# A change to a kernel

A Trainium2 kernel in Tile. Each change is traced through the code before it is run; then its result is given, and at the end why.

## The reference

~~~python
import numpy as np
import jax
import jax.numpy as jnp
def _softmax(x, axis=-1):
    return jax.nn.softmax(x, axis=axis)
def _gelu(x):
    return jax.nn.gelu(x, approximate=True)
def _silu(x):
    return jax.nn.silu(x)
def _sigmoid(x):
    return jax.nn.sigmoid(x)
def _layernorm(x, axis=-1, eps=1e-5):
    m = jnp.mean(x, axis=axis, keepdims=True)
    v = jnp.var(x, axis=axis, keepdims=True)
    return (x - m) / jnp.sqrt(v + eps)
def _scatter_add(tgt, idx, src, axis=0):
    return tgt.at[idx].add(src)
def _segment_sum(src, seg, n):
    return jax.ops.segment_sum(src, seg, n)
kernel_name = 'mk_adj_resnorm_d1_adj_512_30ed13'
def setup_inputs(seed: int = 0):
    np.random.seed(seed)
    _w = jnp.asarray
    def _rec_inputs():
        import jax
        import jax.numpy as jnp
        _gk = jax.random.key(seed)
        x = -0.0002928 + 1 * jax.random.normal(jax.random.fold_in(_gk, 1), (4096, 512), jnp.float32)
        _w = (1.0 + jnp.arange(4096, dtype=jnp.float32)) ** -0.5
        _w = _w / _w.mean()
        _pij = jnp.clip(0.00390625 * _w[:, None] * _w[None, :], 0.0, 1.0)
        _a = jax.random.uniform(jax.random.fold_in(_gk, 2), (4096, 4096)) < _pij
        _a = jnp.logical_or(_a, jnp.eye(4096, dtype=bool))
        _af = _a.astype(jnp.float32)
        _af = _af * jax.random.uniform(jax.random.fold_in(_gk, 3), (4096, 4096), jnp.float32, 0.05, 1e+09)
        adj = _af
        return x, adj
    x, adj = _rec_inputs()
    def _L0_gnn_setup():
        import jax, jax.numpy as jnp
        import numpy as np
        N_HEADS = 4
        N_HIDDEN = 512
        SLOPE = 0.01
        NEG = -1000000000.0
        key = jax.random.key(seed)
        k1, k2, k3, k4 = jax.random.split(key, 4)
        N, F_IN = (8192, 512)
        h = jax.random.normal(k1, (N, F_IN), dtype=jnp.float32)
        W = jax.random.normal(k2, (F_IN, N_HIDDEN * N_HEADS), dtype=jnp.float32) * 0.05
        a = jax.random.normal(k3, (N_HEADS, 2 * N_HIDDEN, 1), dtype=jnp.float32) * 0.05
        adj_mat = jnp.where(jax.random.uniform(k4, (N, N)) < 0.01, 0.0, NEG).astype(jnp.float32)
        return {'h': h, 'adj_mat': adj_mat, 'W': W, 'a': a}
    _L0_gnn_all = _L0_gnn_setup()
    _L0_gnn_in = {k: v for k, v in _L0_gnn_all.items() if k in ('W', 'a', )}
    del _L0_gnn_all
    return {
        "x": x,
        "adj": adj,
        "L0_gnn_W": _L0_gnn_in["W"],
        "L0_gnn_a": _L0_gnn_in["a"],
    }
def reference(x, adj, L0_gnn_W, L0_gnn_a):
    import jax
    import jax.numpy as jnp
    def _L0_gnn_ref(h, adj_mat, W, a):
        import jax, jax.numpy as jnp
        import numpy as np
        N_HEADS = 4
        N_HIDDEN = 512
        SLOPE = 0.01
        NEG = -1000000000.0
        N = h.shape[0]
        ht = (h @ W).reshape(N, N_HEADS, N_HIDDEN).transpose(1, 0, 2)
        a_src = a[:, :N_HIDDEN, 0]
        a_dst = a[:, N_HIDDEN:, 0]
        src = jnp.einsum('hnd,hd->hn', ht, a_src)
        dst = jnp.einsum('hnd,hd->hn', ht, a_dst)
        e = jax.nn.leaky_relu(src[:, :, None] + dst[:, None, :], SLOPE) + adj_mat[None]
        att = jax.nn.softmax(e, axis=-1)
        h_prime = jnp.einsum('hij,hjd->hid', att, ht)
        return h_prime.mean(axis=0)
    x = _layernorm(x + _L0_gnn_ref(x, adj, L0_gnn_W, L0_gnn_a), axis=-1)
    return x
~~~

## The kernel

This version passes the check below.

~~~python
from contextlib import ExitStack
import concourse.bass as bass
import concourse.tile as tile
from concourse import mybir
from concourse.bass import ds, ts
from concourse.masks import make_identity
from concourse._compat import with_exitstack
F32 = mybir.dt.float32
U32 = mybir.dt.uint32
I32 = mybir.dt.int32
AF = mybir.ActivationFunctionType
OP = mybir.AluOpType
AX = mybir.AxisListType
SLOPE = 0.01
EPS = 1e-5
LOWEST = -3.4028234663852886e38
HINTED = tuple(getattr(mybir.EngineType, name) for name in ("PE", "Activation", "DVE", "Pool"))
P = 128
C = 512
E = 32
E_EARLY = 16
E_LAST = 64
EARLY = 18
LAST = 4
@with_exitstack
def gat_resnorm_kernel(
    ctx: ExitStack,
    tc: tile.TileContext,
    x: bass.AP,
    adj: bass.AP,
    W: bass.AP,
    a: bass.AP,
    out: bass.AP,
):
    nc = tc.nc
    N, D = x.shape
    H = a.shape[0]
    KB = D // P
    NB = N // P
    ctx.enter_context(tc.manual_schedule())
    keep = ctx.enter_context(tc.tile_pool(name="keep", bufs=1))
    ident = keep.tile([P, P], F32, name="ident")
    v = keep.tile([P, KB, 2 * H], F32, name="v")
    n_bad = keep.tile([1, NB], I32, name="n_bad")
    any_bad = keep.tile([1, 1], I32, name="any_bad")
    leading_rows(tc, x, adj, W, a, out, ident, v, n_bad, any_bad)
    flag = nc.values_load(any_bad[0:1, 0:1], min_val=0, max_val=N)
    with tc.If(flag > 0, preferred_fallthrough_block=True, label="general"):
        general(tc, x, adj, W, out, ident, v, n_bad)
@with_exitstack
def leading_rows(ctx, tc, x, adj, W, a, out, ident, v, n_bad, any_bad):
    nc = tc.nc
    N, D = x.shape
    H = a.shape[0]
    KB, NB = D // P, N // P
    AHEAD = 5
    Q = 4
    PIECES = 4
    LATE = NB - Q
    BEHIND = LATE - Q
    once = ctx.enter_context(tc.tile_pool(name="once", bufs=1))
    adj_pool = ctx.enter_context(tc.tile_pool(name="adj_pool", bufs=AHEAD + 1))
    y_pool = ctx.enter_context(tc.tile_pool(name="y_pool", bufs=4))
    lead_pool = ctx.enter_context(tc.tile_pool(name="lead_pool", bufs=1))
    LEADS = (8, 8, LAST)
    small = ctx.enter_context(tc.tile_pool(name="small", bufs=5))
    rows = ctx.enter_context(tc.tile_pool(name="rows", bufs=2))
    psum = ctx.enter_context(tc.tile_pool(name="psum", bufs=4, space=bass.MemoryType.PSUM))
    adj_rows = adj.rearrange("(p nb) m -> nb p m", nb=NB)
    spans = ((E_EARLY, 0, EARLY), (E, EARLY, NB - LAST), (E_LAST, NB - LAST, NB))
    adj_segs = {e: adj.rearrange("n (s e) -> (n s) e", e=e) for e, _, _ in spans}
    x_rows = x.rearrange("(p nb) d -> p nb d", nb=NB)
    out_rows = out.rearrange("(p nb) d -> p nb d", nb=NB)
    w_blocks = W.rearrange("(p kb) (h d) -> p (kb h) d", p=P, h=H)
    once.tile([P, 24], F32, name="pad")
    hold = once.tile([P, NB, D], F32, name="hold")
    w_at = NB - KB * H
    w_sum = once.tile([P, KB, D], F32, name="w_sum")
    a_rows = once.tile([2 * H, D], F32, name="a_rows")
    once.tile([P, 32], F32, name="pad_end")
    adj_t = {}
    def pieces(ib):
        return PIECES if ib == NB - 1 else 2 if ib >= LATE else 1
    def load_adj(ib):
        if 0 <= ib < NB:
            t = adj_t[ib] = adj_pool.tile([P, N], F32, name="adj_t")
            n = pieces(ib)
            for k in range(n):
                nc.sync.dma_start(t[:, ts(k, N // n)], adj_rows[ib][:, ts(k, N // n)])
    def load_x(lo, n):
        nc.sync.dma_start(hold[:, ds(lo, n), :], x_rows[:, ds(lo, n), :])
    def load_w(kb, n):
        nc.sync.dma_start(hold[:, ds(w_at + kb * H, n * H), :], w_blocks[:, ds(kb * H, n * H), :])
    load_adj(0)
    for s in range(2):
        for h in range(0, H, H // 2):
            nc.scalar.dma_start(
                a_rows[ds(s * H + h, H // 2), :], a[ds(h, H // 2), ts(s, D), :].rearrange("h d o -> h (d o)")
            )
    for kb in range(0, KB, 2):
        load_w(kb, 2)
        load_adj(kb // 2 + 1)
    for ib in range(KB // 2 + 1, AHEAD):
        load_adj(ib)
    load_x(0, Q)
    make_identity(nc, ident)
    first = once.tile([P, NB], U32, name="first")
    for e, lo, hi in spans:
        nc.gpsimd.iota(
            first[:, lo:hi], pattern=[[N // e, hi - lo]], base=lo * N // e, channel_multiplier=NB * N // e
        )
    ones = once.tile([P, P], F32, name="ones")
    nc.gpsimd.memset(ones, 1.0)
    width = once.tile([P, len(spans)], U32, name="width")
    for k, (e, _, _) in enumerate(spans):
        nc.gpsimd.iota(width[:, k : k + 1], pattern=[[0, 1]], base=e, channel_multiplier=0)
    power = once.tile([P, 3], F32, name="power")
    nc.gpsimd.memset(power, -0.5)
    eps = once.tile([P, 1], F32, name="eps")
    nc.gpsimd.memset(eps, EPS)
    top = once.tile([P, NB, 8], F32, name="top")
    inner = once.tile([P, NB, 8], F32, name="inner")
    xx = once.tile([P, NB], F32, name="xx")
    nm = once.tile([P, NB], F32, name="nm")
    sd = once.tile([P, NB], F32, name="sd")
    lead_by = once.tile([P, 1], F32, name="lead_by")
    def span_of(ib):
        return next(k for k, (_, lo, hi) in enumerate(spans) if lo <= ib < hi)
    seg_of, at_of, lead_of, y_t, yt_of, o_ps = {}, {}, {}, {}, {}, {}
    def segment_maxima(ib, lo, hi):
        e = spans[span_of(ib)][0]
        if lo == 0:
            seg_of[ib] = small.tile([P, N // e], F32, name=f"seg{e}", bufs=2)
        n = max(pieces(ib), 2)
        for k in range(lo * n // PIECES, hi * n // PIECES):
            nc.vector.tensor_reduce(
                seg_of[ib][:, ts(k, N // e // n)],
                adj_t[ib][:, ts(k, N // n)].rearrange("p (s e) -> p s e", e=e), axis=AX.X, op=OP.max,
            )
    def find_segment(ib):
        seg = seg_of.pop(ib)
        nc.vector.max(out=top[:, ib, :], in_=seg)
        at = at_of[ib] = small.tile([P, 8], U32, name="at")
        nc.vector.max_index(at, top[:, ib, :], seg)
        if ib < NB - 1:
            fetch_segment(ib)
    def fetch_segment(ib):
        at = at_of.pop(ib)
        row = small.tile([P, 1], U32, name="row")
        nc.gpsimd.tensor_tensor(row, at[:, 0:1], first[:, ib : ib + 1], op=OP.add)
        k = span_of(ib)
        e = spans[k][0]
        lead = lead_pool.tile([P, e], F32, name=f"lead{e}", bufs=LEADS[k])
        nc.gpsimd.indirect_dma_start(
            out=lead, out_offset=None, in_=adj_segs[e],
            in_offset=bass.IndirectOffsetOnAxis(ap=row[:, :1], axis=0),
        )
        lead_of[ib] = lead
        if ib < NB - 1:
            start = at_of[ib] = small.tile([P, 1], U32, name="start")
            nc.gpsimd.tensor_tensor(start, at[:, 0:1], width[:, k : k + 1], op=OP.mult)
    def gather_rows(ib, col):
        y = y_t[ib] = y_pool.tile([P, D], F32, name="y")
        nc.gpsimd.indirect_dma_start(
            out=y, out_offset=None, in_=x,
            in_offset=bass.IndirectOffsetOnAxis(ap=col[:, :1], axis=0),
        )
    def find_inner(ib):
        nc.vector.max(out=inner[:, ib, :], in_=lead_of[ib])
    def find_column(ib):
        if ib < BEHIND:
            find_inner(ib)
        within = small.tile([P, 8], U32, name="within")
        nc.vector.max_index(within, top[:, ib, :], lead_of[ib])
        col = small.tile([P, 1], U32, name="col")
        nc.gpsimd.tensor_tensor(col, at_of.pop(ib), within[:, 0:1], op=OP.add)
        gather_rows(ib, col)
    def find_column_in_row(ib):
        col = small.tile([P, 8], U32, name="col")
        nc.vector.max_index(col, top[:, ib, :], adj_t[ib])
        gather_rows(ib, col)
    def turn(ib):
        y = y_t.pop(ib)
        tp = psum.tile([P, KB, P], F32, name="tp", bufs=2)
        for kb in range(KB):
            nc.tensor.transpose(tp[:, kb, :], y[:, ds(kb, P, KB)], ident)
        yt = yt_of[ib] = rows.tile([P, KB, P], F32, name="yt")
        nc.scalar.copy(yt, tp)
    def residual(ib):
        start = ib not in o_ps
        if start:
            o_ps[ib] = psum.tile([P, D], F32, name="o")
        nc.tensor.matmul(o_ps[ib], ident, hold[:, ib, :], start=start, stop=False)
    def products(ib, lo=0, hi=KB):
        start = ib not in o_ps
        if start:
            o_ps[ib] = psum.tile([P, D], F32, name="o")
        for kb in range(lo, hi):
            nc.tensor.matmul(
                o_ps[ib], yt_of[ib][:, kb, :], w_sum[:, kb, :],
                start=(start and kb == 0), stop=(kb == KB - 1),
            )
    def row_norm(ib):
        sq = rows.tile([P, D], F32, name="sq")
        nc.scalar.activation(sq, hold[:, ib, :], AF.Square, accum_out=xx[:, ib : ib + 1])
    def put_by(ib):
        if ib == BEHIND:
            o_ps["by"] = adj_pool.tile([P, N // D, D], F32, name="adj_t")
        nc.scalar.copy(o_ps["by"][:, ib - BEHIND, :], o_ps.pop(ib))
    def add_x(engine, ib):
        o = o_ps[ib] = o_ps["by"][:, ib - BEHIND, :]
        engine.tensor_add(o, o, hold[:, ib, :])
    def stats(ib):
        o, i = o_ps[ib], slice(ib, ib + 1)
        sq = rows.tile([P, D], F32, name="sq")
        nc.scalar.activation(sq, o, AF.Identity, scale=-1.0 / D, accum_out=nm[:, i])
        sq = rows.tile([P, D], F32, name="sq")
        nc.scalar.activation(sq, o, AF.Square, bias=nm[:, i], accum_out=sd[:, i])
    def rstd(i):
        nc.gpsimd.tensor_scalar(sd[:, i], sd[:, i], 1.0 / D, EPS, op0=OP.mult, op1=OP.add)
        nc.gpsimd.tensor_tensor(sd[:, i], sd[:, i], power[:, : i.stop - i.start], op=OP.pow)
        nc.gpsimd.tensor_mul(nm[:, i], nm[:, i], sd[:, i])
    def finish(ib):
        i = slice(ib, ib + 1)
        nc.scalar.activation(hold[:, ib, :], o_ps.pop(ib), AF.Identity, bias=nm[:, i], scale=sd[:, i])
    def residual_in_halves(ib):
        o_ps[ib] = [psum.tile([P, D // 2], F32, name="o") for _ in range(2)]
        for k, o in enumerate(o_ps[ib]):
            nc.tensor.matmul(o, ident, hold[:, ib, ts(k, D // 2)], start=True, stop=False)
    def products_of_half(ib, k):
        for kb in range(KB):
            nc.tensor.matmul(
                o_ps[ib][k], yt_of[ib][:, kb, :], w_sum[:, kb, ts(k, D // 2)],
                start=False, stop=(kb == KB - 1),
            )
    mean_var, rt = {}, {}
    def moments(ib):
        if ib < NB - 1:
            st = small.tile([P, nc.vector.BN_STATS_DIM], F32, name="st", bufs=2)
            nc.vector.bn_stats(st, o_ps[ib])
        else:
            st = halves_st
        mv = mean_var[ib] = small.tile([P, nc.vector.BN_AGGR_DIM], F32, name="mv", bufs=3)
        nc.vector.bn_aggr(mv, st)
        r = rt[ib] = sd[:, ib : ib + 1]
        nc.scalar.activation(r, mv[:, 1:2], AF.Sqrt, bias=eps)
    def factor(ib, shift=False):
        nc.vector.reciprocal(rt[ib], rt[ib])
        if shift:
            nc.vector.scalar_tensor_tensor(
                nm[:, ib : ib + 1], mean_var[ib][:, 0:1], -1.0, rt[ib], op0=OP.mult, op1=OP.mult
            )
    def normalise(ib, o, columns=slice(0, D)):
        nc.vector.tensor_scalar(
            hold[:, ib, columns], o, mean_var[ib][:, 0:1], rt[ib], op0=OP.subtract, op1=OP.mult
        )
    halves_st = once.tile([P, 2, nc.vector.BN_STATS_DIM], F32, name="halves_st")
    def stats_of_half(ib, k):
        nc.vector.bn_stats(halves_st[:, k, :], o_ps[ib][k])
    def finish_in_halves(ib):
        halves, i = o_ps.pop(ib), slice(ib, ib + 1)
        normalise(ib, halves[0], slice(0, D // 2))
        nc.scalar.activation(hold[:, ib, D // 2 :], halves[1], AF.Identity, bias=nm[:, i], scale=sd[:, i])
    def store(queue, lo, n):
        queue.dma_start(out_rows[:, ds(lo, n), :], hold[:, ds(lo, n), :])
    def mean_of_heads(kb):
        o = psum.tile([P, D], F32, name="o")
        for h in range(H):
            nc.tensor.matmul(o, ident, hold[:, w_at + kb * H + h, :], start=(h == 0), stop=(h == H - 1))
        nc.scalar.activation(w_sum[:, kb, :], o, AF.Copy, scale=1.0 / H)
    at_d = once.tile([P, KB, 2 * H], F32, name="at_d")
    vn = once.tile([P, 1], F32, name="vn")
    pv = psum.tile([P, KB, 2 * H], F32, name="pv", bufs=1)
    def turn_a():
        tp = psum.tile([P, KB, P], F32, name="tp", bufs=2)
        for k in range(KB):
            nc.tensor.transpose(tp[:, k, : 2 * H], a_rows[:, ts(k, P)], ident[: 2 * H, : 2 * H])
        nc.scalar.copy(at_d, tp[:, :, : 2 * H])
    def turn_w(kb, h):
        tp = psum.tile([P, KB, P], F32, name="tp", bufs=2)
        for k in range(KB):
            nc.tensor.transpose(tp[:, k, :], hold[:, w_at + kb * H + h, ts(k, P)], ident)
        wt = rows.tile([P, KB, P], F32, name="wt")
        nc.scalar.copy(wt, tp)
        return wt
    def head_vector(kb, h, wt):
        for k in range(KB):
            nc.tensor.matmul(
                pv[:, kb, h : 2 * H : H], wt[:, k, :], at_d[:, k, h : 2 * H : H],
                start=(k == 0), stop=(k == KB - 1),
            )
    def head_norms():
        nc.vector.tensor_copy(v, pv)
        vv = once.tile([P, KB, 2 * H], F32, name="vv")
        nc.vector.tensor_mul(vv, v, v)
        pn = psum.tile([P, KB, 2 * H], F32, name="px", bufs=1)
        nc.tensor.matmul(pn, ones, vv, start=True, stop=True)
        n2 = once.tile([P, 2 * H], F32, name="n2")
        nc.vector.tensor_reduce(n2, pn.rearrange("p k c -> p c k"), axis=AX.X, op=OP.add)
        nc.scalar.activation(n2, n2, AF.Sqrt)
        both = once.tile([P, H], F32, name="both")
        nc.vector.tensor_add(both, n2[:, :H], n2[:, H:])
        nc.vector.tensor_reduce(vn, both, axis=AX.X, op=OP.max)
    xg = once.tile([1, 1], F32, name="xg")
    of_bound = {}
    def bound(part):
        if part == 0:
            xm = once.tile([P, 1], F32, name="xm")
            nc.vector.tensor_reduce(xm, xx, axis=AX.X, op=OP.max)
            px = of_bound[0] = psum.tile([1, P], F32, name="px", bufs=1)
            nc.tensor.transpose(px, xm, ident)
        elif part == 1:
            nc.vector.tensor_reduce(xg, of_bound[0], axis=AX.X, op=OP.max)
        elif part == 2:
            pb = of_bound[2] = psum.tile([P, 1], F32, name="px", bufs=1)
            nc.tensor.matmul(pb, ones[0:1, :], xg, start=True, stop=True)
        else:
            nc.vector.tensor_mul(lead_by, of_bound[2], vn)
            nc.vector.tensor_scalar(lead_by, lead_by, 1.05, 110.0, op0=OP.mult, op1=OP.add)
    gap = once.tile([P, NB], F32, name="gap")
    def test():
        a1 = top[:, :, 0]
        nc.vector.tensor_tensor(gap, top[:, :, 1], inner[:, :, 1], op=OP.max)
        size = once.tile([P, NB], F32, name="size")
        nc.vector.scalar_tensor_tensor(size, a1, -1.0, a1, op0=OP.mult, op1=OP.max)
        nc.vector.tensor_sub(gap, a1, gap)
        nc.vector.tensor_scalar(size, size, -(2.0 ** -22), lead_by, op0=OP.mult, op1=OP.subtract)
        nc.vector.scalar_tensor_tensor(gap, gap, 0.9999, size, op0=OP.mult, op1=OP.add)
        nc.vector.tensor_scalar(gap, gap, 0.0, None, op0=OP.is_gt)
    def count():
        pg = psum.tile([1, NB], F32, name="px", bufs=1)
        nc.tensor.matmul(pg, ones[:, 0:1], gap, start=True, stop=True)
        return pg
    def report(pg):
        nc.vector.tensor_scalar(n_bad, pg, -1.0, float(P), op0=OP.mult, op1=OP.add)
        total = once.tile([1, 1], F32, name="total")
        nc.vector.tensor_reduce(total, pg, axis=AX.X, op=OP.add)
        nc.vector.tensor_scalar(any_bad, total, -1.0, float(N), op0=OP.mult, op1=OP.add)
    x_at = {Q - 1: (Q, 2 * Q), 3 * Q - 1: (3 * Q, Q), 4 * Q - 1: (4 * Q, 2 * Q)}
    vectors = [(kb, h) for kb in range(KB) for h in range(H)]
    vectors_at = {t: 2 if t < 3 else 1 for t in range(1, 15)}
    COLUMN, PROJECT, STATS, FINISH = 2, 3, 4, 6
    for t in range(NB):
        if t == NB // 2:
            tc.mark_branch_hint_location("general", engines=HINTED)
        if t in x_at:
            load_x(*x_at[t])
        if t + AHEAD == NB - 1:
            load_x(LATE, Q)
        load_adj(t + AHEAD)
        middle = 1 if t == NB - 1 else 2
        segment_maxima(t, 0, middle)
        if t >= COLUMN:
            find_column(t - COLUMN)
        segment_maxima(t, middle, PIECES)
        pair = FINISH <= t < BEHIND + FINISH and t % 2 == 0
        if pair:
            rstd(slice(t - FINISH, t - FINISH + 2))
        if t == NB - 1:
            for ib in (BEHIND, BEHIND + 2):
                load_x(ib, 2)
        find_segment(t)
        if t < 2:
            mean_of_heads(t)
        elif t == 2:
            mean_of_heads(2)
            mean_of_heads(3)
        if t == 0:
            turn_a()
        turned = [(*vectors[0], turn_w(*vectors.pop(0))) for _ in range(vectors_at.get(t, 0))]
        if t == 16:
            head_norms()
        ib = t - PROJECT
        if t == NB - 1:
            for late in range(LATE, NB):
                row_norm(late)
        if t == NB - 2:
            residual(LATE)
            residual(LATE + 1)
        if ib >= 0:
            turn(ib)
            if ib > BEHIND:
                products(ib - 1, KB - 1, KB)
            if ib < BEHIND:
                residual(ib)
        for some in turned:
            head_vector(*some)
        if ib >= 0:
            products(ib, 0, KB if ib < BEHIND else KB - 1)
        if t >= BEHIND + STATS:
            put_by(t - STATS)
        elif t >= STATS:
            stats(t - STATS)
            row_norm(t - STATS)
        if pair:
            finish(t - FINISH)
            finish(t - FINISH + 1)
    for ib in range(BEHIND, LATE):
        row_norm(ib)
    nc.scalar.activation(xx, xx, AF.Sqrt)
    for ib in range(0, 2 * Q, Q):
        store(nc.sync, ib, Q)
    for ib in range(2 * Q, 4 * Q, 2):
        store(nc.sync, ib, 2)
    for ib in range(4 * Q, BEHIND, Q):
        store(nc.sync, ib, Q)
    add_x(nc.gpsimd, BEHIND)
    find_column(NB - 2)
    fetch_segment(NB - 1)
    add_x(nc.gpsimd, BEHIND + 1)
    find_column_in_row(NB - 1)
    add_x(nc.gpsimd, BEHIND + 2)
    products(LATE, KB - 1, KB)
    turn(NB - 3)
    residual_in_halves(NB - 1)
    products(NB - 3, 0, 1)
    stats(BEHIND)
    bound(0)
    moments(LATE)
    bound(1)
    products(NB - 3, 1, KB - 1)
    bound(2)
    stats(BEHIND + 1)
    factor(LATE)
    normalise(LATE, o_ps.pop(LATE))
    for ib in range(BEHIND, NB):
        find_inner(ib)
    bound(3)
    test()
    turn(NB - 2)
    stats(BEHIND + 2)
    rstd(slice(BEHIND, BEHIND + 3))
    products(NB - 3, KB - 1, KB)
    pg = count()
    products(NB - 2, 0, KB - 1)
    report(pg)
    moments(NB - 3)
    factor(NB - 3)
    normalise(NB - 3, o_ps.pop(NB - 3))
    turn(NB - 1)
    products(NB - 2, KB - 1, KB)
    add_x(nc.vector, LATE - 1)
    finish(BEHIND)
    finish(BEHIND + 1)
    moments(LATE - 1)
    finish(BEHIND + 2)
    products_of_half(NB - 1, 0)
    products_of_half(NB - 1, 1)
    nc.vector.tensor_add(hold[:, NB - 2, :], o_ps[NB - 2], hold[:, NB - 2, :])
    o_ps[NB - 2] = hold[:, NB - 2, :]
    moments(NB - 2)
    factor(LATE - 1, shift=True)
    finish(LATE - 1)
    stats_of_half(NB - 1, 0)
    factor(NB - 2)
    normalise(NB - 2, o_ps.pop(NB - 2))
    stats_of_half(NB - 1, 1)
    moments(NB - 1)
    factor(NB - 1, shift=True)
    finish_in_halves(NB - 1)
    for ib, n in ((LATE, 2), (BEHIND, 2), (BEHIND + 2, 2), (NB - 2, 1)):
        store(nc.sync, ib, n)
    store(nc.sync, NB - 1, 1)
@with_exitstack
def general(ctx, tc, x, adj, W, out, ident, v, n_bad):
    nc = tc.nc
    N, D = x.shape
    KB, NB, NCH, Q = D // P, N // P, N // C, C // P
    H = v.shape[2] // 2
    const = ctx.enter_context(tc.tile_pool(name="const", bufs=1))
    x_sb = const.tile([P, NB, D], F32, name="x_sb")
    dst_b = const.tile([P, H, N], F32, name="dst_b")
    src = const.tile([P, NB, H], F32, name="src")
    w_sb = const.tile([P, KB, H * D], F32, name="w_sb")
    x_blocks = x.rearrange("(nb p) d -> p nb d", p=P)
    w_blocks = W.rearrange("(kb p) m -> p kb m", p=P)
    with ExitStack() as pre:
        sd_all = pre.enter_context(tc.tile_pool(name="all", bufs=1)).tile([2 * H, N], F32, name="sd_all")
        two = pre.enter_context(tc.tile_pool(name="two", bufs=2))
        pps = pre.enter_context(tc.tile_pool(name="pps", bufs=2, space=bass.MemoryType.PSUM))
        for g in range(NCH):
            nc.gpsimd.dma_start(x_sb[:, ts(g, Q), :], x_blocks[:, ts(g, Q), :])
        for kb in range(KB):
            nc.gpsimd.dma_start(w_sb[:, kb, :], w_blocks[:, kb, :])
        for g in range(NCH):
            xT = two.tile([P, KB, C], F32, name="xT")
            for q in range(Q):
                ps = pps.tile([P, KB, P], F32, name="ps_x")
                for kb in range(KB):
                    nc.tensor.transpose(ps[:, kb, :], x_sb[:, g * Q + q, ds(kb, P, KB)], ident)
                nc.scalar.copy(xT[:, :, ts(q, P)], ps)
            ps = pps.tile([2 * H, C], F32, name="ps_sd")
            for kb in range(KB):
                nc.tensor.matmul(ps, v[:, kb, :], xT[:, kb, :], start=(kb == 0), stop=(kb == KB - 1))
            sd = sd_all[:, ts(g, C)]
            nc.vector.tensor_copy(sd, ps)
            for h in range(H):
                pb = pps.tile([P, C], F32, name="ps_b")
                one_hot = ident[: 2 * H, H + h : H + h + 1].to_broadcast([2 * H, P])
                nc.tensor.matmul(pb, one_hot, sd, start=True, stop=True)
                nc.vector.tensor_copy(dst_b[:, h, ts(g, C)], pb)
        for g in range(NCH):
            pt = pps.tile([P, Q, 2 * H], F32, name="ps_s")
            for q in range(Q):
                rows_of = sd_all[:, ds(g * Q + q, P, NB)]
                nc.tensor.transpose(pt[:, q, :], rows_of, ident[: 2 * H, : 2 * H])
            nc.vector.tensor_copy(src[:, ts(g, Q), :], pt[:, :, :H])
    score = ctx.enter_context(tc.tile_pool(name="score", bufs=1))
    turned = ctx.enter_context(tc.tile_pool(name="turned", bufs=2))
    stat = ctx.enter_context(tc.tile_pool(name="stat", bufs=2))
    psum = ctx.enter_context(tc.tile_pool(name="psum_g", bufs=2, space=bass.MemoryType.PSUM))
    def block(ib):
        src_i = stat.tile([P, H], F32, name="src_i", bufs=1)
        nc.vector.tensor_copy(src_i, src[:, ds(ib, 1), :].rearrange("p o h -> p (o h)"))
        held = psum.tile([P, D], F32, name="o_ps", bufs=1)
        adj_t = score.tile([P, N], F32, name="adj_g")
        nc.gpsimd.dma_start(adj_t, adj[ds(ib, P, NB), :])
        for h in range(H):
            s = score.tile([P, N], F32, name="s")
            nc.scalar.activation(s, dst_b[:, h, :], AF.Identity, bias=src_i[:, h : h + 1])
            nc.vector.scalar_tensor_tensor(s, s, SLOPE, s, op0=OP.mult, op1=OP.max)
            m = stat.tile([P, 1], F32, name="m")
            nc.vector.tensor_tensor_reduce(
                out=s, in0=s, in1=adj_t, scale=1.0, scalar=LOWEST, op0=OP.add, op1=OP.max, accum_out=m
            )
            nc.vector.tensor_scalar_mul(m, m, -1.0)
            z = stat.tile([P, 1], F32, name="z")
            nc.scalar.activation(s, s, AF.Exp, bias=m, accum_out=z)
            y_ps = psum.tile([P, D], F32, name="y_ps")
            for c in range(NCH):
                ps = psum.tile([P, Q, P], F32, name="pt_ps")
                for q in range(Q):
                    nc.tensor.transpose(ps[:, q, :], s[:, ds(c * C + q * P, P)], ident)
                pt = turned.tile([P, Q, P], F32, name="pt")
                (nc.scalar.copy if c % 2 else nc.vector.tensor_copy)(pt, ps)
                for q in range(Q):
                    nc.tensor.matmul(
                        y_ps, pt[:, q, :], x_sb[:, c * Q + q, :],
                        start=(c == 0 and q == 0), stop=(c == NCH - 1 and q == Q - 1),
                    )
            nc.vector.tensor_scalar_mul(z, z, float(H))
            nc.vector.reciprocal(z, z)
            y = turned.tile([P, D], F32, name="y_g")
            nc.vector.tensor_scalar_mul(y, y_ps, z)
            ps = psum.tile([P, Q, P], F32, name="pt_ps")
            for q in range(Q):
                nc.tensor.transpose(ps[:, q, :], y[:, ts(q, P)], ident)
            yt = turned.tile([P, KB, P], F32, name="pt")
            nc.scalar.copy(yt, ps)
            for kb in range(KB):
                nc.tensor.matmul(
                    held, yt[:, kb, :], w_sb[:, kb, ts(h, D)],
                    start=(h == 0 and kb == 0), stop=(h == H - 1 and kb == KB - 1),
                )
        r = turned.tile([P, D], F32, name="y_g")
        nc.gpsimd.dma_start(r, x[ds(ib, P, NB), :])
        nc.vector.tensor_add(r, r, held)
        st = stat.tile([P, nc.vector.BN_STATS_DIM], F32, name="st_g")
        nc.vector.bn_stats(st, r)
        mv = stat.tile([P, nc.vector.BN_AGGR_DIM], F32, name="mv_g")
        nc.vector.bn_aggr(mv, st)
        sd = stat.tile([P, 1], F32, name="sd_g")
        nc.vector.tensor_scalar_add(sd, mv[:, 1:2], EPS)
        nc.scalar.activation(sd, sd, AF.Sqrt)
        nc.vector.reciprocal(sd, sd)
        nc.vector.tensor_scalar(r, r, mv[:, 0:1], sd, op0=OP.subtract, op1=OP.mult)
        nc.gpsimd.dma_start(out[ds(ib, P, NB), :], r)
    with tc.For_i(0, NB, 1) as ib:
        of_block = stat.tile([1, 1], I32, name="of_block", bufs=1)
        nc.vector.tensor_copy(of_block, n_bad[0:1, ds(ib, 1)])
        here = nc.values_load(of_block[0:1, 0:1], min_val=0, max_val=P)
        with tc.If(here > 0):
            block(ib)
_INS = ['x', 'adj', 'L0_gnn_W', 'L0_gnn_a']
_OUTS = [((4096, 512), 'float32')]
def kernel(**inputs):
    import numpy as _np
    import concourse.bacc as _bacc
    import concourse.tile as _tile
    from concourse import mybir as _mybir
    from concourse.bass_utils import run_bass_kernel_spmd as _run
    nc = _bacc.Bacc("TRN2", target_bir_lowering=False, num_devices=1)
    arrays, args = {}, []
    for name in _INS:
        a = _np.ascontiguousarray(inputs[name])
        arrays[f"in_{name}_dram"] = a
        args.append(nc.dram_tensor(f"in_{name}_dram", a.shape, _mybir.dt.from_np(a.dtype), kind="ExternalInput").ap())
    for i, (shape, dtype) in enumerate(_OUTS):
        dt = _mybir.dt.from_np(_np.dtype(dtype))
        args.append(nc.dram_tensor(f"out_{i}_dram", shape, dt, kind="ExternalOutput").ap())
    with _tile.TileContext(nc) as tc:
        gat_resnorm_kernel(tc, *args)
    r = _run(nc, [arrays], core_ids=[0])
    got = tuple(r.results[0][f"out_{i}_dram"] for i in range(len(_OUTS)))
    return got[0]
~~~

## The check

Each version is built for the chip and then run in the instruction-level simulator with its race detector on. The run must end, and the outputs must be finite and agree with the reference within bounds. A version can fail by a data race, a semaphore race, a deadlock, NaN or inf, wrong values, a read of memory that it has not written, or a refusal by the build. The simulator fills memory that was never written with NaN and refuses most reads of bytes that still belong to an earlier tile. Tile gives a tile its slot at its first write; tiles of one tag take their slots in the order in which the code first writes them, while other ready work may be reordered; a deadlock over slots is found when the kernel is built.

## Change 1, to the kernel above

~~~diff
--- before.py
+++ after.py
@@ -6,6 +6,7 @@
 from concourse.masks import make_identity
 from concourse._compat import with_exitstack
 F32 = mybir.dt.float32
+BF16 = mybir.dt.bfloat16
 U32 = mybir.dt.uint32
 I32 = mybir.dt.int32
 AF = mybir.ActivationFunctionType
@@ -22,6 +23,8 @@
 E_LAST = 64
 EARLY = 18
 LAST = 4
+SKIP = 8192
+TABLED = range(1, 28)
 @with_exitstack
 def gat_resnorm_kernel(
     ctx: ExitStack,
@@ -40,19 +43,19 @@
     ctx.enter_context(tc.manual_schedule())
     keep = ctx.enter_context(tc.tile_pool(name="keep", bufs=1))
     ident = keep.tile([P, P], F32, name="ident")
-    v = keep.tile([P, KB, 2 * H], F32, name="v")
     n_bad = keep.tile([1, NB], I32, name="n_bad")
     any_bad = keep.tile([1, 1], I32, name="any_bad")
-    leading_rows(tc, x, adj, W, a, out, ident, v, n_bad, any_bad)
+    leading_rows(tc, x, adj, W, a, out, ident, n_bad, any_bad)
     flag = nc.values_load(any_bad[0:1, 0:1], min_val=0, max_val=N)
     with tc.If(flag > 0, preferred_fallthrough_block=True, label="general"):
-        general(tc, x, adj, W, out, ident, v, n_bad)
+        general(tc, x, adj, W, a, out, ident, n_bad)
 @with_exitstack
-def leading_rows(ctx, tc, x, adj, W, a, out, ident, v, n_bad, any_bad):
+def leading_rows(ctx, tc, x, adj, W, a, out, ident, n_bad, any_bad):
     nc = tc.nc
     N, D = x.shape
     H = a.shape[0]
     KB, NB = D // P, N // P
+    RB = NB - 1
     AHEAD = 5
     Q = 4
     PIECES = 4
@@ -66,11 +69,11 @@
     small = ctx.enter_context(tc.tile_pool(name="small", bufs=5))
     rows = ctx.enter_context(tc.tile_pool(name="rows", bufs=2))
     psum = ctx.enter_context(tc.tile_pool(name="psum", bufs=4, space=bass.MemoryType.PSUM))
-    adj_rows = adj.rearrange("(p nb) m -> nb p m", nb=NB)
+    adj_rows = adj[P:, :].rearrange("(p nb) m -> nb p m", nb=RB)
     spans = ((E_EARLY, 0, EARLY), (E, EARLY, NB - LAST), (E_LAST, NB - LAST, NB))
     adj_segs = {e: adj.rearrange("n (s e) -> (n s) e", e=e) for e, _, _ in spans}
-    x_rows = x.rearrange("(p nb) d -> p nb d", nb=NB)
-    out_rows = out.rearrange("(p nb) d -> p nb d", nb=NB)
+    x_rows = x[P:, :].rearrange("(p nb) d -> p nb d", nb=RB)
+    out_rows = out[P:, :].rearrange("(p nb) d -> p nb d", nb=RB)
     w_blocks = W.rearrange("(p kb) (h d) -> p (kb h) d", p=P, h=H)
     once.tile([P, 24], F32, name="pad")
     hold = once.tile([P, NB, D], F32, name="hold")
@@ -86,9 +89,14 @@
             t = adj_t[ib] = adj_pool.tile([P, N], F32, name="adj_t")
             n = pieces(ib)
             for k in range(n):
-                nc.sync.dma_start(t[:, ts(k, N // n)], adj_rows[ib][:, ts(k, N // n)])
+                rows_of = adj_rows[ib - 1] if ib else adj[:P, :]
+                nc.sync.dma_start(t[:, ts(k, N // n)], rows_of[:, ts(k, N // n)])
     def load_x(lo, n):
-        nc.sync.dma_start(hold[:, ds(lo, n), :], x_rows[:, ds(lo, n), :])
+        if lo == 0:
+            nc.sync.dma_start(hold[:, 0, :], x[:P, :])
+            lo, n = 1, n - 1
+        if n:
+            nc.sync.dma_start(hold[:, ds(lo, n), :], x_rows[:, ds(lo - 1, n), :])
     def load_w(kb, n):
         nc.sync.dma_start(hold[:, ds(w_at + kb * H, n * H), :], w_blocks[:, ds(kb * H, n * H), :])
     load_adj(0)
@@ -100,14 +108,19 @@
     for kb in range(0, KB, 2):
         load_w(kb, 2)
         load_adj(kb // 2 + 1)
+    load_x(0, 1)
     for ib in range(KB // 2 + 1, AHEAD):
         load_adj(ib)
-    load_x(0, Q)
+    load_x(1, Q - 1)
     make_identity(nc, ident)
     first = once.tile([P, NB], U32, name="first")
     for e, lo, hi in spans:
+        if lo == 0:
+            nc.gpsimd.iota(first[:, 0:1], pattern=[[0, 1]], base=0, channel_multiplier=N // e)
+            lo = 1
         nc.gpsimd.iota(
-            first[:, lo:hi], pattern=[[N // e, hi - lo]], base=lo * N // e, channel_multiplier=NB * N // e
+            first[:, lo:hi], pattern=[[N // e, hi - lo]], base=(P + lo - 1) * N // e,
+            channel_multiplier=RB * N // e,
         )
     ones = once.tile([P, P], F32, name="ones")
     nc.gpsimd.memset(ones, 1.0)
@@ -118,6 +131,14 @@
     nc.gpsimd.memset(power, -0.5)
     eps = once.tile([P, 1], F32, name="eps")
     nc.gpsimd.memset(eps, EPS)
+    zero = once.tile([P, 1], F32, name="zero")
+    nc.gpsimd.memset(zero, 0.0)
+    nth = once.tile([P, 1], I32, name="nth")
+    nc.gpsimd.iota(nth, pattern=[[0, 1]], base=0, channel_multiplier=-1)
+    minus = once.tile([P, 1], F32, name="minus")
+    nc.gpsimd.tensor_copy(minus, nth)
+    ident_b = once.tile([P, P], BF16, name="ident_b")
+    nc.gpsimd.tensor_copy(ident_b, ident)
     top = once.tile([P, NB, 8], F32, name="top")
     inner = once.tile([P, NB, 8], F32, name="inner")
     xx = once.tile([P, NB], F32, name="xx")
@@ -127,6 +148,7 @@
     def span_of(ib):
         return next(k for k, (_, lo, hi) in enumerate(spans) if lo <= ib < hi)
     seg_of, at_of, lead_of, y_t, yt_of, o_ps = {}, {}, {}, {}, {}, {}
+    low_of, pick_of = {}, {}
     def segment_maxima(ib, lo, hi):
         e = spans[span_of(ib)][0]
         if lo == 0:
@@ -159,12 +181,28 @@
         if ib < NB - 1:
             start = at_of[ib] = small.tile([P, 1], U32, name="start")
             nc.gpsimd.tensor_tensor(start, at[:, 0:1], width[:, k : k + 1], op=OP.mult)
+    def clear_rows(ib):
+        y = y_t[ib] = y_pool.tile([P, D], F32, name="y")
+        nc.scalar.copy(y, zero.to_broadcast([P, D]))
     def gather_rows(ib, col):
-        y = y_t[ib] = y_pool.tile([P, D], F32, name="y")
+        if ib not in TABLED:
+            y = y_t[ib] = y_pool.tile([P, D], F32, name="y")
+            nc.gpsimd.indirect_dma_start(
+                out=y, out_offset=None, in_=x,
+                in_offset=bass.IndirectOffsetOnAxis(ap=col[:, :1], axis=0),
+            )
+            return
+        away = small.tile([P, 1], U32, name="away")
+        nc.gpsimd.tensor_scalar(away, col, float(P), float(SKIP), op0=OP.is_lt, op1=OP.mult)
+        there = small.tile([P, 1], U32, name="there")
+        nc.gpsimd.tensor_tensor(there, col, away, op=OP.add)
         nc.gpsimd.indirect_dma_start(
-            out=y, out_offset=None, in_=x,
-            in_offset=bass.IndirectOffsetOnAxis(ap=col[:, :1], axis=0),
+            out=y_t[ib], out_offset=None, in_=x,
+            in_offset=bass.IndirectOffsetOnAxis(ap=there[:, :1], axis=0),
+            bounds_check=N - 1, oob_is_err=False,
         )
+        low = low_of[ib] = small.tile([P, 1], BF16, name="low")
+        nc.gpsimd.tensor_scalar(low, col, float(P), None, op0=OP.min)
     def find_inner(ib):
         nc.vector.max(out=inner[:, ib, :], in_=lead_of[ib])
     def find_column(ib):
@@ -179,13 +217,15 @@
         col = small.tile([P, 8], U32, name="col")
         nc.vector.max_index(col, top[:, ib, :], adj_t[ib])
         gather_rows(ib, col)
-    def turn(ib):
-        y = y_t.pop(ib)
+    def turned_rows(y):
         tp = psum.tile([P, KB, P], F32, name="tp", bufs=2)
         for kb in range(KB):
             nc.tensor.transpose(tp[:, kb, :], y[:, ds(kb, P, KB)], ident)
-        yt = yt_of[ib] = rows.tile([P, KB, P], F32, name="yt")
+        yt = rows.tile([P, KB, P], F32, name="yt")
         nc.scalar.copy(yt, tp)
+        return yt
+    def turn(ib):
+        yt_of[ib] = turned_rows(y_t.pop(ib))
     def residual(ib):
         start = ib not in o_ps
         if start:
@@ -200,6 +240,34 @@
                 o_ps[ib], yt_of[ib][:, kb, :], w_sum[:, kb, :],
                 start=(start and kb == 0), stop=(kb == KB - 1),
             )
+    z = [once.tile([P, D], BF16, name=f"z{k}") for k in range(3)]
+    def fill_table():
+        yt = turned_rows(hold[:, 0, :])
+        o = psum.tile([P, D], F32, name="o")
+        for kb in range(KB):
+            nc.tensor.matmul(o, yt[:, kb, :], w_sum[:, kb, :], start=(kb == 0), stop=(kb == KB - 1))
+        left = rows.tile([P, D], F32, name="left")
+        nc.scalar.copy(left, o)
+        for k in range(3):
+            nc.scalar.copy(z[k], left)
+            if k < 2:
+                rest = rows.tile([P, D], F32, name="left")
+                nc.gpsimd.tensor_sub(rest, left, z[k])
+                left = rest
+    def spread(ib):
+        where = psum.tile([P, P], F32, name="where", bufs=1)
+        nc.tensor.matmul(where, low_of.pop(ib).to_broadcast([P, P]), ident_b, start=True, stop=True)
+        off = rows.tile([P, P], F32, name="off")
+        nc.scalar.activation(off, where, AF.Square, bias=minus)
+        pick = pick_of[ib] = rows.tile([P, P], BF16, name="pick")
+        nc.scalar.activation(pick, off, AF.Relu, bias=1.0, scale=-1.0)
+    def from_table(ib):
+        start = ib not in o_ps
+        if start:
+            o_ps[ib] = psum.tile([P, D], F32, name="o")
+        pick = pick_of.pop(ib)
+        for k in range(3):
+            nc.tensor.matmul(o_ps[ib], pick, z[k], start=(start and k == 0), stop=False)
     def row_norm(ib):
         sq = rows.tile([P, D], F32, name="sq")
         nc.scalar.activation(sq, hold[:, ib, :], AF.Square, accum_out=xx[:, ib : ib + 1])
@@ -262,41 +330,35 @@
         normalise(ib, halves[0], slice(0, D // 2))
         nc.scalar.activation(hold[:, ib, D // 2 :], halves[1], AF.Identity, bias=nm[:, i], scale=sd[:, i])
     def store(queue, lo, n):
-        queue.dma_start(out_rows[:, ds(lo, n), :], hold[:, ds(lo, n), :])
+        if lo == 0:
+            queue.dma_start(out[:P, :], hold[:, 0, :])
+            lo, n = 1, n - 1
+        queue.dma_start(out_rows[:, ds(lo - 1, n), :], hold[:, ds(lo, n), :])
     def mean_of_heads(kb):
         o = psum.tile([P, D], F32, name="o")
         for h in range(H):
             nc.tensor.matmul(o, ident, hold[:, w_at + kb * H + h, :], start=(h == 0), stop=(h == H - 1))
         nc.scalar.activation(w_sum[:, kb, :], o, AF.Copy, scale=1.0 / H)
-    at_d = once.tile([P, KB, 2 * H], F32, name="at_d")
     vn = once.tile([P, 1], F32, name="vn")
-    pv = psum.tile([P, KB, 2 * H], F32, name="pv", bufs=1)
-    def turn_a():
-        tp = psum.tile([P, KB, P], F32, name="tp", bufs=2)
-        for k in range(KB):
-            nc.tensor.transpose(tp[:, k, : 2 * H], a_rows[:, ts(k, P)], ident[: 2 * H, : 2 * H])
-        nc.scalar.copy(at_d, tp[:, :, : 2 * H])
-    def turn_w(kb, h):
-        tp = psum.tile([P, KB, P], F32, name="tp", bufs=2)
-        for k in range(KB):
-            nc.tensor.transpose(tp[:, k, :], hold[:, w_at + kb * H + h, ts(k, P)], ident)
-        wt = rows.tile([P, KB, P], F32, name="wt")
-        nc.scalar.copy(wt, tp)
-        return wt
-    def head_vector(kb, h, wt):
-        for k in range(KB):
-            nc.tensor.matmul(
-                pv[:, kb, h : 2 * H : H], wt[:, k, :], at_d[:, k, h : 2 * H : H],
-                start=(k == 0), stop=(k == KB - 1),
-            )
+    ww = once.tile([P, KB * H], F32, name="ww")
+    aa = once.tile([2 * H, 1], F32, name="aa")
+    def square_sum_of_w(k):
+        sq = rows.tile([P, D], F32, name="sq")
+        nc.scalar.activation(sq, hold[:, w_at + k, :], AF.Square, accum_out=ww[:, k : k + 1])
+    def square_sums_of_a():
+        sq = rows.tile([P, D], F32, name="sq")
+        nc.scalar.activation(sq[: 2 * H, :], a_rows, AF.Square, accum_out=aa)
     def head_norms():
-        nc.vector.tensor_copy(v, pv)
-        vv = once.tile([P, KB, 2 * H], F32, name="vv")
-        nc.vector.tensor_mul(vv, v, v)
-        pn = psum.tile([P, KB, 2 * H], F32, name="px", bufs=1)
-        nc.tensor.matmul(pn, ones, vv, start=True, stop=True)
+        each = once.tile([2 * H, 2 * H], F32, name="each")
+        nc.vector.tensor_scalar_mul(each, ident[: 2 * H, : 2 * H], aa)
+        pw = psum.tile([P, KB * H + 2 * H], F32, name="px", bufs=1)
+        nc.tensor.matmul(pw[:, : KB * H], ones, ww, start=True, stop=True)
+        nc.tensor.matmul(pw[:, KB * H :], ones[: 2 * H, :], each, start=True, stop=True)
+        w2 = once.tile([P, H], F32, name="w2")
+        nc.vector.tensor_reduce(w2, pw[:, : KB * H].rearrange("p (k h) -> p h k", h=H), axis=AX.X, op=OP.add)
         n2 = once.tile([P, 2 * H], F32, name="n2")
-        nc.vector.tensor_reduce(n2, pn.rearrange("p k c -> p c k"), axis=AX.X, op=OP.add)
+        for s in range(2):
+            nc.vector.tensor_mul(n2[:, ts(s, H)], pw[:, ds(KB * H + s * H, H)], w2)
         nc.scalar.activation(n2, n2, AF.Sqrt)
         both = once.tile([P, H], F32, name="both")
         nc.vector.tensor_add(both, n2[:, :H], n2[:, H:])
@@ -337,8 +399,8 @@
         nc.vector.tensor_reduce(total, pg, axis=AX.X, op=OP.add)
         nc.vector.tensor_scalar(any_bad, total, -1.0, float(N), op0=OP.mult, op1=OP.add)
     x_at = {Q - 1: (Q, 2 * Q), 3 * Q - 1: (3 * Q, Q), 4 * Q - 1: (4 * Q, 2 * Q)}
-    vectors = [(kb, h) for kb in range(KB) for h in range(H)]
-    vectors_at = {t: 2 if t < 3 else 1 for t in range(1, 15)}
+    squares = list(range(KB * H))
+    squares_at = {t: 2 if t < 7 else 1 for t in range(3, 15)}
     COLUMN, PROJECT, STATS, FINISH = 2, 3, 4, 6
     for t in range(NB):
         if t == NB // 2:
@@ -365,9 +427,9 @@
         elif t == 2:
             mean_of_heads(2)
             mean_of_heads(3)
+            fill_table()
         if t == 0:
-            turn_a()
-        turned = [(*vectors[0], turn_w(*vectors.pop(0))) for _ in range(vectors_at.get(t, 0))]
+            square_sums_of_a()
         if t == 16:
             head_norms()
         ib = t - PROJECT
@@ -378,15 +440,18 @@
             residual(LATE)
             residual(LATE + 1)
         if ib >= 0:
+            if ib in TABLED:
+                spread(ib)
             turn(ib)
             if ib > BEHIND:
                 products(ib - 1, KB - 1, KB)
             if ib < BEHIND:
                 residual(ib)
-        for some in turned:
-            head_vector(*some)
-        if ib >= 0:
+            if ib in TABLED:
+                from_table(ib)
             products(ib, 0, KB if ib < BEHIND else KB - 1)
+        for _ in range(squares_at.get(t, 0)):
+            square_sum_of_w(squares.pop(0))
         if t >= BEHIND + STATS:
             put_by(t - STATS)
         elif t >= STATS:
@@ -395,6 +460,8 @@
         if pair:
             finish(t - FINISH)
             finish(t - FINISH + 1)
+        if t in TABLED:
+            clear_rows(t)
     for ib in range(BEHIND, LATE):
         row_norm(ib)
     nc.scalar.activation(xx, xx, AF.Sqrt)
@@ -462,11 +529,12 @@
         store(nc.sync, ib, n)
     store(nc.sync, NB - 1, 1)
 @with_exitstack
-def general(ctx, tc, x, adj, W, out, ident, v, n_bad):
+def general(ctx, tc, x, adj, W, a, out, ident, n_bad):
     nc = tc.nc
     N, D = x.shape
     KB, NB, NCH, Q = D // P, N // P, N // C, C // P
-    H = v.shape[2] // 2
+    RB = NB - 1
+    H = a.shape[0]
     const = ctx.enter_context(tc.tile_pool(name="const", bufs=1))
     x_sb = const.tile([P, NB, D], F32, name="x_sb")
     dst_b = const.tile([P, H, N], F32, name="dst_b")
@@ -475,19 +543,42 @@
     x_blocks = x.rearrange("(nb p) d -> p nb d", p=P)
     w_blocks = W.rearrange("(kb p) m -> p kb m", p=P)
     with ExitStack() as pre:
-        sd_all = pre.enter_context(tc.tile_pool(name="all", bufs=1)).tile([2 * H, N], F32, name="sd_all")
+        alone = pre.enter_context(tc.tile_pool(name="all", bufs=1))
+        sd_all = alone.tile([2 * H, N], F32, name="sd_all")
+        v = alone.tile([P, KB, 2 * H], F32, name="v")
+        a_rows = alone.tile([2 * H, D], F32, name="a_rows_g")
+        at_d = alone.tile([P, KB, 2 * H], F32, name="at_d")
         two = pre.enter_context(tc.tile_pool(name="two", bufs=2))
         pps = pre.enter_context(tc.tile_pool(name="pps", bufs=2, space=bass.MemoryType.PSUM))
         for g in range(NCH):
             nc.gpsimd.dma_start(x_sb[:, ts(g, Q), :], x_blocks[:, ts(g, Q), :])
         for kb in range(KB):
             nc.gpsimd.dma_start(w_sb[:, kb, :], w_blocks[:, kb, :])
+        for s in range(2):
+            nc.gpsimd.dma_start(a_rows[ts(s, H), :], a[:, ts(s, D), :].rearrange("h d o -> h (d o)"))
+        ps = pps.tile([P, KB, P], F32, name="ps_x")
+        for k in range(KB):
+            nc.tensor.transpose(ps[:, k, : 2 * H], a_rows[:, ts(k, P)], ident[: 2 * H, : 2 * H])
+        nc.scalar.copy(at_d, ps[:, :, : 2 * H])
+        for kb in range(KB):
+            for h in range(H):
+                ps = pps.tile([P, KB, P], F32, name="ps_x")
+                for k in range(KB):
+                    nc.tensor.transpose(ps[:, k, :], w_sb[:, kb, ds(h * D + k * P, P)], ident)
+                wt = two.tile([P, KB, P], F32, name="wt")
+                nc.scalar.copy(wt, ps)
+                pv = pps.tile([P, 2], F32, name="ps_s")
+                for k in range(KB):
+                    nc.tensor.matmul(
+                        pv, wt[:, k, :], at_d[:, k, h : 2 * H : H], start=(k == 0), stop=(k == KB - 1)
+                    )
+                nc.vector.tensor_copy(v[:, kb, h : 2 * H : H], pv)
         for g in range(NCH):
             xT = two.tile([P, KB, C], F32, name="xT")
             for q in range(Q):
                 ps = pps.tile([P, KB, P], F32, name="ps_x")
                 for kb in range(KB):
-                    nc.tensor.transpose(ps[:, kb, :], x_sb[:, g * Q + q, ds(kb, P, KB)], ident)
+                    nc.tensor.transpose(ps[:, kb, :], x_sb[:, g * Q + q, ts(kb, P)], ident)
                 nc.scalar.copy(xT[:, :, ts(q, P)], ps)
             ps = pps.tile([2 * H, C], F32, name="ps_sd")
             for kb in range(KB):
@@ -499,22 +590,21 @@
                 one_hot = ident[: 2 * H, H + h : H + h + 1].to_broadcast([2 * H, P])
                 nc.tensor.matmul(pb, one_hot, sd, start=True, stop=True)
                 nc.vector.tensor_copy(dst_b[:, h, ts(g, C)], pb)
-        for g in range(NCH):
-            pt = pps.tile([P, Q, 2 * H], F32, name="ps_s")
-            for q in range(Q):
-                rows_of = sd_all[:, ds(g * Q + q, P, NB)]
-                nc.tensor.transpose(pt[:, q, :], rows_of, ident[: 2 * H, : 2 * H])
-            nc.vector.tensor_copy(src[:, ts(g, Q), :], pt[:, :, :H])
+        for ib in range(NB):
+            pt = pps.tile([P, 2 * H], F32, name="ps_s")
+            rows_of = sd_all[:, ds(P + ib - 1, P, RB)] if ib else sd_all[:, :P]
+            nc.tensor.transpose(pt, rows_of, ident[: 2 * H, : 2 * H])
+            nc.vector.tensor_copy(src[:, ib, :], pt[:, :H])
     score = ctx.enter_context(tc.tile_pool(name="score", bufs=1))
     turned = ctx.enter_context(tc.tile_pool(name="turned", bufs=2))
     stat = ctx.enter_context(tc.tile_pool(name="stat", bufs=2))
     psum = ctx.enter_context(tc.tile_pool(name="psum_g", bufs=2, space=bass.MemoryType.PSUM))
-    def block(ib):
+    def block(src_of, adj_of, x_of, out_of):
         src_i = stat.tile([P, H], F32, name="src_i", bufs=1)
-        nc.vector.tensor_copy(src_i, src[:, ds(ib, 1), :].rearrange("p o h -> p (o h)"))
+        nc.vector.tensor_copy(src_i, src_of.rearrange("p o h -> p (o h)"))
         held = psum.tile([P, D], F32, name="o_ps", bufs=1)
         adj_t = score.tile([P, N], F32, name="adj_g")
-        nc.gpsimd.dma_start(adj_t, adj[ds(ib, P, NB), :])
+        nc.gpsimd.dma_start(adj_t, adj_of)
         for h in range(H):
             s = score.tile([P, N], F32, name="s")
             nc.scalar.activation(s, dst_b[:, h, :], AF.Identity, bias=src_i[:, h : h + 1])
@@ -553,7 +643,7 @@
                     start=(h == 0 and kb == 0), stop=(h == H - 1 and kb == KB - 1),
                 )
         r = turned.tile([P, D], F32, name="y_g")
-        nc.gpsimd.dma_start(r, x[ds(ib, P, NB), :])
+        nc.gpsimd.dma_start(r, x_of)
         nc.vector.tensor_add(r, r, held)
         st = stat.tile([P, nc.vector.BN_STATS_DIM], F32, name="st_g")
         nc.vector.bn_stats(st, r)
@@ -564,13 +654,17 @@
         nc.scalar.activation(sd, sd, AF.Sqrt)
         nc.vector.reciprocal(sd, sd)
         nc.vector.tensor_scalar(r, r, mv[:, 0:1], sd, op0=OP.subtract, op1=OP.mult)
-        nc.gpsimd.dma_start(out[ds(ib, P, NB), :], r)
-    with tc.For_i(0, NB, 1) as ib:
+        nc.gpsimd.dma_start(out_of, r)
+    here = nc.values_load(n_bad[0:1, 0:1], min_val=0, max_val=P)
+    with tc.If(here > 0):
+        block(src[:, 0:1, :], adj[:P, :], x[:P, :], out[:P, :])
+    with tc.For_i(0, RB, 1) as ib:
         of_block = stat.tile([1, 1], I32, name="of_block", bufs=1)
-        nc.vector.tensor_copy(of_block, n_bad[0:1, ds(ib, 1)])
+        nc.vector.tensor_copy(of_block, n_bad[:, 1:][0:1, ds(ib, 1)])
         here = nc.values_load(of_block[0:1, 0:1], min_val=0, max_val=P)
         with tc.If(here > 0):
-            block(ib)
+            rows_of = ds(ib, P, RB)
+            block(src[:, 1:, :][:, ds(ib, 1), :], adj[P:, :][rows_of, :], x[P:, :][rows_of, :], out[P:, :][rows_of, :])
 _INS = ['x', 'adj', 'L0_gnn_W', 'L0_gnn_a']
 _OUTS = [((4096, 512), 'float32')]
 def kernel(**inputs):
~~~

### Trace

1. The diff, hunk by hunk.
 - Constants: BF16, `SKIP = 8192`, `TABLED = range(1, 28)`.
 - `v` leaves `keep`; the signatures follow.
 - `RB = 31`. Block 0 becomes rows 0..127, and blocks 1..31 take rows from 128 on, in `adj_rows`, `x_rows`, `out_rows`, `load_adj`, `load_x`, `store` and `first`.
 - New `once` tiles: `zero`, `nth`, `minus`, `ident_b`, `z0..z2`, `ww`, `aa`, `each`, `w2`. `at_d` and `vv` go.
 - `clear_rows` and a bounded gather into y; new `small` tags `away`, `there`, `low`.
 - `fill_table`, `spread`, `from_table`: new tags `left`, `off`, `pick`, and PSUM `where`. PSUM `pv` and SBUF `wt` go.
 - `head_norms` uses Frobenius norms.
 - `general` builds `v` itself, reorders `src`, and peels block 0 from the loop.

2. Row mapping. 4096-128 = 3968 = 128*31, so `"(p nb) m -> nb p m", nb=RB` divides evenly. Block ib, partition p holds row 128+31p+ib-1. `first` has `base=(P + lo - 1) * N // e`, `channel_multiplier=RB * N // e` and step `N // e`. For the first span lo becomes 1, which gives (128+31p+ib-1)*256; column 0 gives p*256. For ib=31, p=127 the row is 128+3937+30 = 4095. The segment index agrees with the loaded rows.

3. Loads and stores. `load_x(0, 1)` loads `hold[:, 0, :]`, and n becomes 0, so the second DMA is skipped. `load_x(1, 3)` reads x_rows 0..2. At t=3, (4,8) reads x_rows 3..10. `store(nc.sync, 0, 4)` writes `out[:P, :]` and out_rows 0..2; every other lo is at least 4. All 32 blocks are stored once.

4. Is W still in `hold` when its squares are read? W occupies blocks 16..31. `squares_at` gives 2 for t=3..6 and 1 for t=7..14: 8+8 = 16 = KB*H. The first x load into block 16 is traced at t=15. The pops end at t=14, and `ww` is read at t=16. Every column of `ww` is therefore written, from W.

5. `head_norms`. `pw` is [P, 24] in the `px` bank. The first matmul writes columns 0..15, the second columns 16..23 with `start=True`. Does the second destroy the first? The Trainium skill's PSUM page says the first-matmul flag clears status bits over the bank and leaves the data; nothing accumulates onto columns 0..15 afterwards, so they stay. `ones[: 2 * H, :]` with `each` (diagonal of `aa`) yields aa[n] in every partition. `w2` reduces "(k h)" over k, matching index kb*H+h. Each `tensor_mul` has one PSUM input and one SBUF input. The product bounds |W_h a| from above: about 25.6*1.13 = 29 per vector, against about 1.3 before. The required lead grows to about 2000 including the `size` term. With adj up to 1e9, about 65,000 entries times 2000/1e9 gives roughly 0.13 expected bad rows. A bad row takes the `general` path, so the result depends on that path too (step 11).

6. Does the table select the right row? `low` = min(col,128); integers through 128 are exact in bf16. `low.to_broadcast([P, P])` as the stationary operand times `ident_b` gives where[m,n] = low[n]. `off` = (low[n]-m)^2 with `minus` = -m. `pick` = relu(1-off) is 1 only at m = low[n]; for 128 there is no match. With `pick` stationary, row n receives z[low[n]]. The z pieces are three successive bf16 remainders, about 24 bits. `fill_table` runs at t=2 after `mean_of_heads(3)`, uses `hold[:, 0, :]` = x[:128], and goes through the same `ds(kb, P, KB)` transposes as y. `finish(0)` overwrites hold block 0 only at t=6, and its read is tracked on the same tile.

7. Does the gather add the same row again? col<128 makes `away` 8192 and `there` ≥ 8192 > `bounds_check=N - 1`, so the row is skipped and y keeps the zero written by `clear_rows`. For col≥128 `there` = col, and z contributes nothing. Exactly one source remains. `y_t[ib]` for ib=1 is cleared at the end of t=1 and gathered at t=3; ib=27 is cleared at t=27 and gathered at t=29. The indices outside TABLED (0, 28..31) still take the old branch, which covers `find_column_in_row` with its [P, 8] col. The skipped rows read no unwritten bytes.

8. Slots of y, bufs=4. First writes run y1 (t=1), y0 (t=2), y2 (t=2), y3 (t=3), y4 (t=4). When y4 needs a slot, turn(0) at t=3 and turn(1) at t=4 are already traced. In the middle, at the end of t=15, y13, y14 and y15 are live. At t=31 turn(28) follows the gather of y29; at the tail y29, y30 and y31 are live. There is no wait on a later instruction.

9. PSUM: tp 2 + o 4 + px 1 + `where` 1 = 8 banks, with `pv` gone. `where` is read by `off` before the next block's spread; PE at block ib+1 waits only on an earlier ScalarE instruction. `from_table` opens o for ib 24..27 with `start and k == 0`, and then `products` finds ib in `o_ps` and does not restart. At t=30, o holds 28, 29, 26 and 27: four, with `put_by(26)` using data already produced. At t=2 the o tiles are made in order, each copied out by ScalarE. `left` reuses its first slot only after the first `tensor_sub` has read it.

10. SBUF bytes per partition, in 32-byte units. Before: keep 800, once 79,968, adj 98,304, y 8192, leads 2560, small 4544, rows 12,288: 206,656. Changes: keep -128; once +3072 (z) +256 +32*3 +64 +32*3 -256 = +3328; small three tags*5*32 = +480; rows -4096 +4096 +1024 +512 = +1536. New total 211,872, against about 208 KiB. It fits with about 1,000 bytes to spare, the unwritten pads counted in; the skill's figure is "about 208 KiB", so a little doubt remains.

11. `general`. `v` is computed from w_sb rows kb*128+p, and xT uses `ts(kb, P)`, the same order. `pv` [P,2] goes to `v[:, kb, h : 2 * H : H]`, covering all columns. `ps_s` is shared, so ps_x, ps_sd, ps_b, ps_s at 2 each make 8 banks. SBUF in `pre` is about 204,192 bytes, below the limit. `src` block ib reads columns 127+ib+31k, at most 4095. Peeled block 0 uses n_bad column 0; the loop runs 0..30 with the tensors offset by 128 rows and by one column or block. `here` is read before any path could overwrite n_bad.

12. Operand legality. GpSimd touches only SBUF: `tensor_sub` takes left and z, and `low` is u32 to bf16. The add in `there` is u32 throughout, which the skill gives as exact. The stationary operand with step 0 lies within the fast-load step range on the TensorE page. `bias=1.0` is an immediate, which the ScalarE page admits; how the builder encodes a float bias is not printed.

13. The faults sought in mapping, slots, banks and arithmetic all closed. The riskiest new access is the gather that leaves rows unwritten; `nc.scalar.copy(y, zero.to_broadcast([P, D]))` two trips earlier closes it. Small doubts remain over the margin of about 1,000 bytes and the builder's view of the broadcast and immediate operands. The version is forecast to pass.

Verdict before the run: it passes the check (chance of passing: 80 in 100).

### Result

The version passed the check. It also gave the right result on a Trainium2 chip.

## Why change 1 passed

A near version read memory that it had not written, or went out of bounds:

~~~text
RuntimeError: Attempt to read data for sbuf tensor ww_145 (id: 37) accessed memory that's partially uninitialized
~~~

From that version to this one:

~~~diff
--- before.py
+++ after.py
@@ -401,5 +401,5 @@
     x_at = {Q - 1: (Q, 2 * Q), 3 * Q - 1: (3 * Q, Q), 4 * Q - 1: (4 * Q, 2 * Q)}
     squares = list(range(KB * H))
-    squares_at = {t: 2 if t < 5 else 1 for t in range(3, 15)}
+    squares_at = {t: 2 if t < 7 else 1 for t in range(3, 15)}
     COLUMN, PROJECT, STATS, FINISH = 2, 3, 4, 6
     for t in range(NB):
~~~

The easiest place to break is the new tile `ww`. `squares` holds KB*H = 16 indices. Each `square_sum_of_w(squares.pop(0))` fills one column through `accum_out=ww[:, k : k + 1]`, and the trip table alone decides how many are filled. `head_norms()` at t == 16 reads the whole tile: `nc.tensor.matmul(pw[:, : KB * H], ones, ww, ...)`.

With `2 if t < 7 else 1` over `range(3, 15)`, trips 3 to 6 pop 8 and trips 7 to 14 pop 8. That is 16, so every column is written before the matmul. The last pop, at t = 14, also comes before the x load that `x_at` places at t = 15, which starts at block 16, where W lies (`w_at` = 16).

The near version has `t < 5`: trips 3 and 4 pop 4, trips 5 to 14 pop 10, together 14. Columns 14 and 15, which are kb = 3 with heads 2 and 3, are never written. Its message says that `ww_145` is "partially uninitialized". It names no instruction; the reader is likely that matmul, the only printed read of `ww`.

The rule is the check's own, and the message shows it at work here: most reads of unwritten bytes are refused, this one of `ww` among them.

The trace in hindsight. The forecast was right. Step 4 decided it: it counted "8+8 = 16 = KB*H" and set the pops against the load at t = 15 and the read at t = 16. Step 13 named the zeroed gather as the riskiest access; the near run instead broke on the count of step 4. The pass settles two open doubts: the build accepts the 211,872 bytes of step 10 and the broadcast stationary operand and `bias=1.0` of step 12. The chip run gave the right result with those operands. Whether `general` ran on these inputs is not shown.

To carry over. When a list of work is spread over loop trips by a table, add up the trips and compare the sum with the width of the tile that is later read whole; check too that the last trip precedes the reload of its source.
